# A change to a kernel

A Trainium2 kernel in raw Bass. Each change is traced through the code before it is run; then its result is given, and at the end why.

## The inputs

From the reference program:

~~~python
kernel_name = 'mk_gps_d2_gnn_r16_a26f34'
~~~

The reference program's inputs, by name, type and shape:

~~~text
x: float32 [3125, 256]
src: int32 [100000]
dst: int32 [100000]
edge_weight: float32 [100000]
L0_gnn_W_self: float32 [256, 256]
L0_gnn_W_neighbor: float32 [256, 256]
L0_gnn_bias: float32 [256]
L0_mix_W_qkv: float32 [256, 768]
L0_mix_b_qkv: float32 [768]
L0_mix_W_out: float32 [256, 256]
L0_mix_b_out: float32 [256]
L0_ffn_W1: float32 [256, 1024]
L0_ffn_b1: float32 [1024]
L0_ffn_Wg: float32 [1024, 8]
L0_ffn_bg: float32 [8]
L0_ffn_Wd: float32 [8, 1024, 256]
L0_ffn_bd: float32 [8, 256]
L1_gnn_weight: float32 [256, 256]
L1_gnn_bias: float32 [256]
L1_mix_Wq: float32 [256, 256]
L1_mix_bq: float32 [256]
L1_mix_Wk: float32 [256, 256]
L1_mix_bk: float32 [256]
L1_mix_Wv: float32 [256, 256]
L1_mix_bv: float32 [256]
L1_mix_Wo: float32 [256, 256]
L1_mix_bo: float32 [256]
L1_mix_W1: float32 [256, 1024]
L1_mix_b1: float32 [1024]
L1_mix_W2: float32 [1024, 256]
L1_mix_b2: float32 [256]
L1_mix_ln1_g: float32 [256]
L1_mix_ln1_b: float32 [256]
L1_mix_ln2_g: float32 [256]
L1_mix_ln2_b: float32 [256]
L1_ffn_Wg: float32 [256, 8]
L1_ffn_bg: float32 [8]
L1_ffn_W1: float32 [8, 256, 512]
L1_ffn_b1: float32 [8, 512]
L1_ffn_W2: float32 [8, 512, 256]
L1_ffn_b2: float32 [8, 256]
~~~

## The kernel

This version passes the check below. Parts that the changes do not touch are left out, as marked.

~~~python
import math
from contextlib import ExitStack
import concourse.bass as bass
from concourse import mybir
F32 = mybir.dt.float32
BF16 = mybir.dt.bfloat16
I32 = mybir.dt.int32
ALU = mybir.AluOpType
ACT = mybir.ActivationFunctionType
AX = mybir.AxisListType
N, E, D = 3125, 100000, 256
B = 125
NB = N // B
# ... lines 14 to 17 left out
CH = GS * GR
GL = 2
NTP = NT + CH + 1
MAXT = NT - CH + 1
H0, E0 = 1024, 8
# ... lines 23 to 28 left out
G = 5
NS = NB // G
HALVES = ((0, 3 * B), (3 * B, G * B))
# ... lines 32 to 38 stand in the diff
AP = 4
ALL = tuple(range(GR))
LO, HI = ALL[:GR // 2], ALL[GR // 2:]
MID = {"rows": ((0, LO),), "heads": ((0, HI),), "norm": ((1, LO),), "hidden": ((1, HI),),
# ... lines 43 to 45 left out
ds = bass.ds
def take(eng, sem, n=1):
    eng.wait_ge(sem, n)
    eng.sem_clear(sem)
class Chain:
    def __init__(self, eng, sem):
        self.eng, self.sem, self.n = eng, sem, 0
# ... lines 53 to 56 left out
    def restart(self):
        if self.n:
            self.eng.sem_clear(self.sem)
        self.n = 0
def program(nc, a, out):
    ctx = ExitStack()
    with ctx:
        def sb(name, shape, dt=F32):
            return ctx.enter_context(nc.sbuf_tensor(name, shape, dt))
        def sem(name):
            return ctx.enter_context(nc.semaphore(name))
        def pair(name):
            return [sem(name + "0"), sem(name + "1")]
        banks = [ctx.enter_context(nc.psum_tensor(f"bank{i}", [128, 512], F32)) for i in range(8)]
        ps_agg, ps_kv = banks[0], banks[7]
        ps_t, ps_h, ps_y = banks[1:3], banks[3:5], banks[5:7]
        ps_u = (banks[3], banks[4], banks[2], banks[7])
        feat0 = nc.dram_tensor("feat0", (N, D), F32).ap()
        feat1 = nc.dram_tensor("feat1", (N, D), F32).ap()
        rows_a = nc.dram_tensor("rows_a", (N, 2 * D), F32).ap()
        rows_b = nc.dram_tensor("rows_b", (N, 3 * D), F32).ap()
# ... lines 78 to 85 stand in the diff
        block_n = nc.dram_tensor("block_n", (NB, 1), I32).ap()
        ident = sb("ident", [128, 128])
        iota = sb("iota", [B, B])
        base = sb("base", [B, NB])
        base_col = sb("base_col", [NB, 1])
# ... lines 91 to 97 stand in the diff
        zero_r = sb("zero_r", [1, 512], BF16)
        dst_f = sb("dst_f", [B, NTP])
        w_f = sb("w_f", [B, NTP])
        src_i = sb("src_i", [B, NTP], I32)
        lo_tab = sb("lo_tab", [1, NB], I32)
# ... lines 103 to 107 left out
        idx_tail = sb("idx_tail", [B, 1], I32)
# ... lines 109 to 111 left out
        w_tail = sb("w_tail", [B, 1])
# ... lines 113 to 132 stand in the diff
        w_exp = [sb(f"w_exp{i}", [128, 2 * KC * H1]) for i in range(2)]
# ... lines 134 to 146 left out
        be = sb("be", [B, 2, D])
# ... lines 148 to 151 left out
        bias0 = bias_f[:, 0:4 * D]
# ... lines 153 to 174 stand in the diff
        y_big = xg[0:B, 0:NB, 0:D]
        msg = [cut(12800 + 1280 * j, 1280).rearrange("p (i n) -> p i n", i=G) for j in range(2)]
# ... lines 177 to 183 stand in the diff
        mv = sb("mv", [B, G, 2])
# ... lines 185 to 187 left out
        cum = cut(12700, G * E0).rearrange("p (i e) -> p i e", i=G)
# ... lines 189 to 192 left out
        def scratch(rows, at, n):
            return xg[0:rows, at:at + n, :].rearrange("p a b -> p (a b)")
        e_i32 = [scratch(TR, 4 * i, 4)[:, 0:TC * B].bitcast(I32) for i in range(2)]
        e_f32 = [scratch(TR, 8 + 4 * i, 4)[:, 0:TC * B] for i in range(3)]
        dig_lo, dig_hi = (cut(2560 + i * (NT // 2), NT // 2).bitcast(BF16) for i in range(2))
        oh_lo = [cut(2560 + NT + i * (DT * B // 2), DT * B // 2).bitcast(BF16)
# ... lines 199 to 205 stand in the diff
        l_x, l_edge, l_w0, l_wh, l_l1, l_c, l_bc, l_b1 = (
            sem(n) for n in ("x_loaded", "edges_loaded", "w_mix0_loaded", "w_hid0_loaded", "w_layer1_loaded",
                             "w_c_loaded", "biases_c_loaded", "b1_loaded"))
        const_full, edge_f_full, edge_ps_full, edge_ps_free = (
# ... lines 210 to 214 left out
        deg_full, deg_free, deg_ps_full = pair("degree_onehot_full"), pair("degree_onehot_free"), sem("degree_counted")
# ... lines 216 to 226 left out
        y_dve, y_free = pair("y_ps_full"), pair("y_ps_free")
# ... lines 228 to 237 left out
        y_stored = pair("results_landed")
# ... lines 239 to 241 left out
        rowa_full, rowa_free, rowa_in, rowa_used = (
# ... lines 243 to 259 stand in the diff
        loop_done = sem("projection_loop_done")
        dve_s, act_s = sem("vector_steps"), sem("scalar_steps")
        def rows(ap, s):
            return ap[ds(s * (G * B), G * B), :].rearrange("(i p) d -> p i d", p=B)
# ... lines 264 to 269 left out
        def by_part(ap):
            return ap.rearrange("(b p) d -> p b d", p=B)
# ... lines 272 to 281 left out
        @block.sync
# ... lines 283 to 289 stand in the diff
                sp.wait_ge((rowx_free, fout_free)[layer], 16)
                sp.wait_ge(scattered, 16 * (NB * (1, 3)[layer] + 1))
                for e in range(E0):
                    n = sp.value_load(pair_tab[0:1, e:e + 1], min_val=1, max_val=MAXP)
                    with sp.Fori(0, n) as t:
                        take(sp, xin_free)
                        sp.dma_start(x_in, pair_rows(sorted_in, e, t)).then_inc(xin_full, 16)
                take(sp, xin_free)
                sp.dma_start(x_in, pair_rows(sorted_in, 0, 0)).then_inc(xin_full, 16)
# ... lines 299 to 337 left out
            def x_rows(s):
                take(sp, xa_used)
                sp.dma_start(y, rows(feat0, s)).then_inc(xa_in, 16)
                sp.dma_start(x1, rows(a["x"], s)).then_inc(xa_in, 16)
# ... lines 342 to 357 stand in the diff
            with sp.Fori(0, NS) as s:
                take(sp, rowa_used)
                sp.dma_start(row_a, rows(rows_a, s)).then_inc(rowa_in, 16)
                take(sp, aggs_ready)
                sp.dma_start(agg_s[:, :, 0:D], rows(agg_rows0, s)).then_inc(rowa_in, 16)
# ... lines 363 to 373 stand in the diff
            sp.dma_start(w_h[:, :, :], wview(a["L1_mix_W1"])).then_inc(l_c, 16)
# ... lines 375 to 378 left out
            with sp.Fori(0, NS) as s:
                take(sp, q_full)
                sp.dma_start(rows(rows_b[:, 2 * D:3 * D], s), q1).then_inc(q_free, 16)
# ... lines 382 to 385 left out
            def nodes_in(s):
                take(sp, rowb_used)
                sp.dma_start(row_b, rows(rows_b, s)).then_inc(rowb_in, 16)
            def aggregates_in(s):
                take(sp, aggs_ready)
                take(sp, aggs_used)
# ... lines 392 to 398 stand in the diff
                nodes_in(p + 1)
                result_out(p)
# ... lines 401 to 423 stand in the diff
            chain(pool.memset(ident[:, :], 0.0))
# ... lines 425 to 431 stand in the diff
            chain(pool.affine_select(out=ident[:, :], in_=ident[:, :], compare_op=ALU.not_equal, fill=1.0,
                                     base=0, pattern=[[-1, 128]], channel_multiplier=1))
            pool.iota(iota[:, :], [[1, B]], base=0, channel_multiplier=0, allow_small_or_imprecise_dtypes=True)
            pool.iota(base[:, :], [[B, NB]], base=0, channel_multiplier=0, allow_small_or_imprecise_dtypes=True)
            chain(pool.iota(base_col[:, :], [[1, 1]], base=0, channel_multiplier=B, allow_small_or_imprecise_dtypes=True))
            pool.memset(dst_f[:, NT:], -1.0)
            pool.memset(w_f[:, NT:], 0.0)
# ... lines 439 to 445 stand in the diff
            take(pool, scratch_free)
            chain(pool.memset(xg[:, :, D:D + 1], 1.0))
            chain.restart()
            pool.wait_ge(feat0_stored, 80)
            pool.wait_ge(tables_loaded, 64)
            def indices(g):
                lo = pool.value_load(lo_tab[0:1, g % NB:g % NB + 1], min_val=0, max_val=NT - 1)
                pool.tensor_copy(idx_cur[g % 2][:, :], src_i[:, ds(lo, CH)]).then_inc(idx_full, 1)
            def gather(layer, b, feat):
# ... lines 455 to 457 left out
                for k in range(GR):
# ... lines 459 to 461 left out
                    for s in range(GS * k, GS * k + GS):
                        pool.indirect_dma_start(
                            xg[:, s, 0:D], None, feat,
                            bass.IndirectOffsetOnAxis(ap=idx_cur[g % 2][:, s:s + 1], axis=0)).then_inc(xg_full[s // GL], 16)
                with pool.Fori(0, n):
                    take(pool, tail_idx)
                    pool.indirect_dma_start(
                        xg[:, CH, 0:D], None, feat,
                        bass.IndirectOffsetOnAxis(ap=idx_tail[:, 0:1], axis=0)).then_inc(tail_full, 16)
            def expert_w(layer, e):
# ... lines 472 to 474 left out
                if layer == 0:
                    pool.dma_start(wd_sb[e % 2], a["L0_ffn_Wd"][e].rearrange("(j p) d -> p j d", p=128)).then_inc(full, 16)
                    pool.dma_start(be[:, e % 2, :], row(a["L0_ffn_bd"][e])).then_inc(full, 16)
                else:
                    pool.dma_start(w1e_sb[e % 2], wview(a["L1_ffn_W1"][e])).then_inc(full, 16)
                    pool.dma_start(w2e_sb[e % 2], a["L1_ffn_W2"][e].rearrange("(j p) d -> p j d", p=128)).then_inc(full, 16)
# ... lines 481 to 498 stand in the diff
                        expert_w(layer, e + 2)
            def scatter(n, src):
                take(pool, pos_full)
                for k in range(n):
                    for i in range(G):
                        pool.indirect_dma_start(
                            sorted_in, bass.IndirectOffsetOnAxis(ap=pos_cur[:, k, i:i + 1], axis=0),
                            src[:, i, :], None).then_inc(scattered, 16)
            def zero_tails(layer):
                take(pool, tails_known)
# ... lines 509 to 526 stand in the diff
            for e in range(2):
                expert_w(0, e)
# ... lines 529 to 546 stand in the diff
                gather(1, b, feat1)
                if b == NS:
# ... lines 549 to 563 stand in the diff
                return pe.matmul(o, w, r, start=first, stop=last, skip_group_check=not check)
            def zero(ps, cols, start, stop):
                return mm(ps[:, 0:cols], zero_w[:, :], zero_r[:, 0:cols], start, stop, False)
            def turn(ps, at, src, n=B):
                return pe.transpose(ps[:, at:at + n], src, ident[0:n, 0:n])
            def turn_rows(*srcs):
                for i in range(G):
                    take(pe, t_free[i % 2])
                    for n, src in enumerate(srcs):
                        for c in range(KC):
                            last = turn(ps_t[i % 2], B * (KC * n + c), src[:, i, 128 * c:128 * c + 128])
                    last.then_inc(t_act[i % 2], 1)
# ... lines 576 to 579 left out
            def at(k, i):
                return t4[:, k, B * i:B * i + B]
            pe.wait_ge(const_full, 1)
# ... lines 583 to 609 left out
            def aggregate(b, cols, layer, before, groups=ALL):
                landed = (b + layer * NB + 1) * (16 * GL)
                landed = landed if isinstance(landed, int) else pe.snap(landed)
                if groups[0] == 0:
                    take(pe, agg_free)
                for k in groups:
                    take(pe, oh_full[k])
                    for s in range(GS * k, GS * k + GS):
                        if s % GL == 0:
                            pe.wait_ge(xg_full[s // GL], landed)
# ... lines 620 to 623 left out
                if groups[-1] == GR - 1:
                    first = pe.value_load(cum_tab[0:1, ds(b, 1)], min_val=0, max_val=MAXT * NB)
                    n = pe.value_load(tail_n[0:1, ds(b, 1)], min_val=1, max_val=MAXT)
                    with pe.Fori(0, n) as c:
                        take(pe, tail_oh_full)
                        pe.wait_ge(tail_full, pe.snap((before + first + c + 1) * 16))
                        mm(ps_agg[0:B, 0:cols], oh[:, CH, :], xg[:, CH, 0:cols], False, False, False).then_inc(tail_free, 1)
# ... lines 631 to 653 left out
            def ranks():
# ... lines 655 to 659 left out
                mm(ps_t[0][0:B, E0 * G:E0 * G + E0], ones[0:B, :], cum[:, G - 1, :], True, True).then_inc(ps_full, 1)
            def experts(layer, w1, w2, n):
# ... lines 662 to 668 left out
                pe.wait_ge(routes_full, layer + 1)
# ... lines 670 to 672 left out
                for e in range(E0):
                    trips = pe.value_load(pair_tab[0:1, e:e + 1], min_val=1, max_val=MAXP)
                    pe.wait_ge(w_full[e % 2], loads(layer, e))
# ... lines 676 to 772 left out
            def project1(s):
                pe.wait_ge(nodes_full, s + 1)
# ... lines 775 to 839 left out
            def graph(b, plan):
# ... lines 841 to 843 left out
                for i in range(G):
                    turned(i)
                    take(pe, y_free[i % 2])
                    for c in range(KC):
                        last = mm(ps_y[i % 2][0:B, 0:D], at(c, i), wn[:, c, :], c == 0, c == 1)
# ... lines 849 to 855 stand in the diff
                beside("ranks", b, plan)
                ranks()
            with pe.Fori(0, NS - 1) as p:
# ... lines 859 to 864 left out
        def _(act):
# ... lines 866 to 891 left out
            def keep_aggregate(b, ap):
# ... lines 893 to 897 left out
                act.dma_start(ap[ds(b * B, B), :], agg_t[:, 0:cols]).then_inc(aggt_free, 16)
                chain.restart()
# ... lines 900 to 903 left out
# ... lines 904 to 914 stand in the diff
                for e in range(E0):
                    trips = act.value_load(pair_tab[0:1, e:e + 1], min_val=1, max_val=MAXP)
                    with act.Fori(0, trips):
# ... lines 918 to 925 left out
            with act.Fori(0, NS) as s:
# ... lines 927 to 937 left out
                act.activation(st[:, 3, :], st[:, 2, :], ACT.Sqrt).then_inc(act_out, 1)
# ... lines 939 to 946 left out
            def layer0(s, more):
# ... lines 948 to 959 left out
# ... lines 960 to 965 stand in the diff
# ... lines 966 to 969 left out
            with act.Fori(0, NS - 1) as s:
                layer0(s, AB)
# ... lines 972 to 979 stand in the diff
# ... lines 980 to 1013 left out
        def _(dve):
            chain = Chain(dve, dve_s)
            ts, tt, stt = dve.tensor_scalar, dve.tensor_tensor, dve.scalar_tensor_tensor
# ... lines 1017 to 1036 left out
            def norm(dst, src, g=None, beta=None):
                norm_sums(src)
                norm_rows(dst, src, g, beta)
# ... lines 1040 to 1049 left out
            dve.wait_ge(const_full, 1)
# ... lines 1051 to 1156 left out
            def tails(b, weighted):
# ... lines 1158 to 1160 left out
                with dve.Fori(0, n) as c:
                    at = nc.s_assert_within(dve.snap(lo + c + CH), 0, NTP - 1,
                                            skip_runtime_bounds_check_because="a block's last tile lies inside the table")
                    take(dve, tail_free)
                    dve.tensor_copy(idx_tail[:, :], src_i[:, ds(at, 1)]).then_inc(tail_idx, 1)
# ... lines 1166 to 1168 left out
                    if weighted:
                        ts(oh[:, CH, :], iota[:, :], dst_tail[:, 0:1], w_tail[:, 0:1],
                           ALU.is_equal, ALU.mult).then_inc(tail_oh_full, 1)
                    else:
                        ts(oh[:, CH, :], iota[:, :], dst_tail[:, 0:1], None, ALU.is_equal).then_inc(tail_oh_full, 1)
# ... lines 1174 to 1187 left out
            def attend0(s, more):
                take(dve, xa_in, 32)
                dve.sem_inc(v_full, 1)
                for i in range(G):
# ... lines 1192 to 1198 left out
                    if i < G - 1:
                        last.then_inc(y_free[i % 2], 1)
                chain(last)
                dve.sem_inc(y_free[0], 1)
# ... lines 1203 to 1245 left out
            dve.sem_inc(y_free[0], 1)
# ... lines 1247 to 1249 left out
            dve.sem_inc(y_free[1], 1)
# ... lines 1251 to 1272 left out
            def positions(s, masks):
                take(dve, ps_full)
                pr = ps_t[0][0:B, 0:E0 * G].rearrange("p (i e) -> p i e", i=G)
                chain(tt(lg[:, :, :], pr, cnt[:, :].unsqueeze(1).to_broadcast([B, G, E0]), ALU.add))
                chain(tt(cnt[:, :], cnt[:, :], ps_t[0][0:B, E0 * G:E0 * G + E0], ALU.add))
                dve.sem_inc(t_free[0], 1)
                for k, mask in enumerate(masks):
# ... lines 1280 to 1293 stand in the diff
                         pair_at[:, :].unsqueeze(1).to_broadcast([B, E0, MAXP]), ALU.is_ge))
                chain(dve.tensor_reduce(pairs_f[:, :], pair_msk[:, :, :], AX.X, ALU.add))
                chain(ts(pairs_f[:, :], pairs_f[:, :], 1.0, None, ALU.max))
                chain(dve.tensor_copy(pair_tab[:, :], pairs_f[0:1, :]))
                chain(dve.memset(before_f[:, :], 0.0))
                chain(dve.tensor_tensor_scan(before_f[:, 1:E0 + 1], ones[0:B, 0:E0], pairs_f[:, :], 0.0,
                                             ALU.mult, ALU.add))
# ... lines 1301 to 1315 stand in the diff
                    dve.wait_ge(w_full[e % 2], loads(layer, e))
# ... lines 1317 to 1335 stand in the diff
                        onehots(s * AB + AA * NS + i, True)
# ... lines 1337 to 1347 left out
                each(lambda i: tt(x1[:, i, :], ps_y[i % 2][0:B, 0:D], row_a[:, i, 0:D], ALU.add), y_dve, y_free)
                dve.sem_inc(rowx_full, 1)
                if not isinstance(s, int) or s < NS - 1:
                    dve.sem_inc(rowa_used, 1)
                hots(1)
# ... lines 1353 to 1359 stand in the diff
                degs(2)
# ... lines 1361 to 1363 left out
                chain(tt(lg[:, :, :], pg, bg_bc[:, :].unsqueeze(1).to_broadcast([B, G, 8]), ALU.add))
# ... lines 1365 to 1384 left out
                chain.restart()
            def nodes1(s):
                at = slice(G * s, G * s + G)
                h, n = h_big[:, at, :], n_big[:, at, :]
                dve.wait_ge(rowx_in, 16)
                dve.wait_ge(step_got[s], 16 * G)
                for i in range(G):
                    last = stt(out=h[:, i, :], in0=y_big[:, G * s + i, :], scalar=p_tab[:, G * s + i:G * s + i + 1],
                               in1=h[:, i, :], op0=ALU.mult, op1=ALU.add)
# ... lines 1394 to 1404 stand in the diff
                dve.memset(v1[:, :, :, 128:129], 1.0)
                for i in range(G):
                    take(dve, h_dve[i % 2])
                    tt(row_a[:, i, :], ps_h[i % 2][0:B, :], bias1[:, 0:512], ALU.add).then_inc(h_free[i % 2], 1)
                    take(dve, y_dve[i % 2])
                    last = tt(v1[:, i, :, 0:128], ps_y[i % 2][0:B, 0:D].rearrange("p (c n) -> p c n", c=2),
                              bias1[:, 2 * D:3 * D].rearrange("p (c n) -> p c n", c=2), ALU.add)
                    if i < G - 1:
# ... lines 1413 to 1418 stand in the diff
                take(dve, act_out2[1])
                chain(stt(out=ek[:, :, D:2 * D], in0=row_a[:, :, D:2 * D], scalar=0.0, in1=ek[:, :, D:2 * D],
# ... lines 1421 to 1435 left out
            take(dve, deg_ps_full)
# ... lines 1437 to 1453 stand in the diff
            dve.sem_inc(loop_done, 1)
            dve.sem_inc(rowb_used, 1)
            dve.sem_inc(fout_free, 16)
# ... lines 1457 to 1462 left out
            chain(last)
# ... lines 1464 to 1471 stand in the diff
                for j, groups in plan.get(stage, ()):
# ... lines 1473 to 1507 left out
            def graph(s, b, plan):
# ... lines 1509 to 1514 left out
                for i in range(G):
                    last = ts(agg_s[:, i, 0:D], agg_s[:, i, 0:D], rs[:, i:i + 1], None, ALU.mult)
                chain(last)
                dve.sem_inc(v_full, 1)
                for j, groups in plan.get("aggs", ()):
# ... lines 1520 to 1527 stand in the diff
                chain(stt(out=row_a[:, :, 0:D], in0=row_a[:, :, 0:D], scalar=0.0, in1=row_a[:, :, D:2 * D],
                          op0=ALU.max, op1=ALU.add))
# ... lines 1530 to 1536 stand in the diff
                pg = ps_t[0][0:B, 0:8 * G].rearrange("p (i e) -> p i e", i=G)
                chain(tt(lg[:, :, :], pg, bg_bc[:, :].unsqueeze(1).to_broadcast([B, G, 8]), ALU.add))
# ... lines 1539 to 1549 left out
            with dve.Fori(0, NS - 1) as p:
                mixer(p * AP + NQ, MID)
                graph(p, p * AP + NQ, MID)
# ... lines 1553 to 1582 stand in the diff
# ... lines 1583 to 1598 left out
~~~

## The check

Each version is built for the chip and then run in the instruction-level simulator with its race detector on. The run must end, and the outputs must be finite and agree with the reference within bounds. A version can fail by a data race, a semaphore race, a deadlock, NaN or inf, wrong values, a read of memory that it has not written, or a refusal by the build. The simulator fills memory that was never written with NaN and refuses most reads of bytes that still belong to an earlier tile.

## Change 1, to the kernel above

~~~diff
--- before.py
+++ after.py
@@ -32,7 +32,6 @@
 PT = 2 * B
 MAXP = -(-N // PT)
 CAP = N + PT
-ALLP = 2 * N // PT + E0
 DT = 20
 TAIL = G * B + PT
 AA, AB = 1, 5
@@ -78,8 +77,8 @@
         agg_rows0 = nc.dram_tensor("agg_rows0", (N, D), F32).ap()
         agg_rows1 = nc.dram_tensor("agg_rows1", (N, D + 1), F32).ap()
         rows_x = nc.dram_tensor("rows_x", (N, D), F32).ap()
-        sorted_in = nc.dram_tensor("sorted_in", (E0 * CAP, D), F32).ap()
-        sorted_out = nc.dram_tensor("sorted_out", (ALLP * PT, D), F32).ap()
+        sorted_in = nc.dram_tensor("sorted_in", (E0 * CAP, D + 1), F32).ap()
+        expert_rows = nc.dram_tensor("expert_rows", (N, D), F32).ap()
         tile_min = nc.dram_tensor("tile_min", (TR, TC), F32).ap()
         tile_max = nc.dram_tensor("tile_max", (TR, TC), F32).ap()
         block_lo = nc.dram_tensor("block_lo", (NB, 1), I32).ap()
@@ -91,7 +90,8 @@
         ones = sb("ones", [128, B])
         below = sb("below", [B, B])
         next_col = sb("next_col", [B, 1])
-        zeros = sb("zeros", [B, D])
+        pad_rows = sb("pad_rows", [B, D + 1])
+        id_tab = sb("id_tab", [B, NB])
         region = sb("region", [B, E0])
         pair_at = sb("pair_at", [B, MAXP])
         zero_w = sb("zero_w", [1, 128], BF16)
@@ -113,20 +113,15 @@
         xg = sb("xg", [B, CH + 1, D + 1])
         oh = sb("oh", [B, CH + 1, B])
         inv_out = sb("inv_out", [B, NB])
-        pos_f = sb("pos_f", [B, 2, NB])
-        pos_up = sb("pos_up", [B, 2, NB])
-        pos_out = sb("pos_out", [B, 2, NB])
-        pos_tab = sb("pos_tab", [B, 2, NB], I32)
         pos_cur = sb("pos_cur", [B, 2, G], I32)
-        pos_get = [sb(f"pos_get{j}", [B, 2, G], I32) for j in range(2)]
         p_tab = sb("p_tab", [B, NB])
-        p_cur = sb("p_cur", [B, G])
+        ids_next = sb("ids_next", [B, 2])
+        ids_cur = sb("ids_cur", [B, 2], I32)
         cnt = sb("cnt", [B, E0])
         count = sb("count", [B, E0])
         pair_msk = sb("pair_msk", [B, E0, MAXP])
         pairs_f = sb("pairs_f", [B, E0])
         before_f = sb("before_f", [B, E0 + 1])
-        shift = sb("shift", [B, E0])
         before_tab = sb("before_tab", [1, E0], I32)
         tail_tab = sb("tail_tab", [1, E0], I32)
         pair_tab = sb("pair_tab", [1, E0], I32)
@@ -153,22 +148,22 @@
         bias1 = bias_f[:, 4 * D:7 * D]
         bc = bias
         bg_bc = sb("bg_bc", [B, E0])
-        arena = sb("arena", [128, 19020])
+        arena = sb("arena", [128, 19085])
         def cut(at, n, parts=B):
             return arena[0:parts, at:at + n]
         row_a = cut(0, 2560).rearrange("p (i n) -> p i n", i=G)
         row_b = cut(2560, 3840).rearrange("p (i n) -> p i n", i=G)
-        x1, y, f_out = (cut(n, 1280).rearrange("p (i n) -> p i n", i=G) for n in (6400, 7680, 8960))
-        x_in = cut(8960, PT // B * D).rearrange("p (i n) -> p i n", i=2)
-        y_out = cut(8960 + PT // B * D, PT // B * D).rearrange("p (i n) -> p i n", i=2)
+        x1, f_out = (cut(n, 1280).rearrange("p (i n) -> p i n", i=G) for n in (6400, 8965))
+        y_ids, r_ids = (cut(n, G * (D + 1)).rearrange("p (i n) -> p i n", i=G) for n in (7680, 17800))
+        y, r_out = y_ids[:, :, 0:D], r_ids[:, :, 0:D]
+        x_in = cut(8965, PT // B * (D + 1)).rearrange("p (i n) -> p i n", i=2)
+        y_out = cut(9479, PT // B * D).rearrange("p (i n) -> p i n", i=2)
         t4 = sb("t4", [128, 2500])[:, :].rearrange("p (k n) -> p k n", k=4)
         ht = cut(12800, 5000, 128).rearrange("p (j n) -> p j n", j=8)
         ek = cut(12800, 2560).rearrange("p (i n) -> p i n", i=G)
         v1 = cut(15360, G * 258).rearrange("p (i c n) -> p i c n", i=G, c=2)
         t4f = cut(12800, 512, 128)
         bv_rows = cut(13312, 250, 128).rearrange("p (c n) -> p c n", c=2)
-        sums = [(x1, y, row_a[:, :, 0:D], f_out),
-                tuple(xg[0:B, G * k:G * k + G, 0:D] for k in range(4))]
         x_big = cut(0, 6400).rearrange("p (b d) -> p b d", b=NB)
         h_big = x_big
         n_big = cut(6400, 6400).rearrange("p (b d) -> p b d", b=NB)
@@ -177,7 +172,7 @@
         q1 = cut(2560, 1280).rearrange("p (i n) -> p i n", i=G)
         agg_t = sb("agg_t", [B, D + 1])
         b_tmp = agg_t[:, 0:D]
-        agg_s = cut(10240, G * (D + 1)).rearrange("p (i n) -> p i n", i=G)
+        agg_s = cut(10245, G * (D + 1)).rearrange("p (i n) -> p i n", i=G)
         kvf = cut(17800, 512, 128)
         st = sb("st", [B, 12, G])
         bn6 = sb("bn6", [B, G, 6])
@@ -199,7 +194,7 @@
                  .rearrange("p (l t) -> p l t", t=DT) for i in range(2)]
         oh_hi = [cut(18360 + i * (DT * NB // 2), DT * NB // 2).bitcast(BF16)
                  .rearrange("p (l t) -> p l t", t=DT) for i in range(2)]
-        iota_t = cut(8960, DT * B // 2).bitcast(BF16).rearrange("p (l t) -> p l t", t=DT)
+        iota_t = cut(8965, DT * B // 2).bitcast(BF16).rearrange("p (l t) -> p l t", t=DT)
         src_lo, src_hi = cut(2560 + NT, NT), cut(2560 + 2 * NT, NT)
         range_t = scratch(NB, 0, 16)
         t_min, t_max, t_msk, t_val, t_iot = (range_t[:, NT * i:NT * i + NT] for i in range(5))
@@ -243,17 +238,15 @@
             sem(n) for n in ("row_a_full", "row_a_stored", "row_a_loaded", "row_a_used"))
         rowb_in, rowb_used = sem("row_b_loaded"), sem("row_b_used")
         q_full, q_free, phi_full = sem("queries1_full"), sem("queries1_stored"), sem("phi_full")
-        rowx_full, rowx_free, rowx_in, rowx_used = (
-            sem(n) for n in ("resid_full", "resid_stored", "resid_loaded", "resid_used"))
+        rowx_full, rowx_free, rowx_in = sem("resid_full"), sem("resid_stored"), sem("resid_loaded")
         pos_full, scattered = sem("positions_made"), sem("rows_scattered")
-        got, got_used, sum_in = pair("results_gathered"), pair("results_used"), pair("sum_rows_loaded")
-        sum_full, sum_free = pair("sum_full"), pair("sum_stored")
-        routes_full, tails_known, tails_stored, sorted_done, out_filled = (
-            sem(n) for n in ("routes_made", "tails_known", "tails_stored", "results_stored", "results_filled"))
-        xin_full, xin_free, yout_full, yout_free = (
-            sem(n) for n in ("sorted_rows_loaded", "sorted_rows_used", "results_full", "results_out"))
+        routes_full, tails_known, tails_stored, sorted_done = (
+            sem(n) for n in ("routes_made", "tails_known", "tails_stored", "results_stored"))
+        xin_full, xin_free, yout_free = (
+            sem(n) for n in ("sorted_rows_loaded", "sorted_rows_used", "results_out"))
+        yout_full, ids_full, ids_free = pair("results_full"), sem("next_ids_full"), sem("next_ids_free")
         fout_full, fout_free = sem("f_out_full"), sem("f_out_stored")
-        nodes_full, nodes_stored = sem("nodes1_full"), sem("nodes1_stored")
+        nodes_full, nodes_stored, head_stored = sem("nodes1_full"), sem("nodes1_stored"), sem("nodes1_head_stored")
         msg_full, msg_stored = sem("messages1_full"), pair("messages1_stored")
         step_got = [sem(f"step_results_gathered{s}") for s in range(NS)]
         aggs_used = sem("step_aggs_used")
@@ -283,7 +276,7 @@
         def _(sp):
             for s in (rowa_free, rowx_free, aggt_free, q_free):
                 sp.sem_inc(s, 16)
-            for s in (xin_free, yout_free):
+            for s in (xin_free, yout_free, ids_free):
                 sp.sem_inc(s, 1)
             def sorted_rows(layer):
                 sp.wait_ge(routes_full, layer + 1)
@@ -342,16 +335,10 @@
             def keep_rows_a(s):
                 take(sp, rowa_full)
                 sp.dma_start(rows(rows_a, s), row_a).then_inc(rowa_free, 16)
-            ov = sorted_out.rearrange("(g i p) d -> g p i d", p=B, i=6)
-            def fill_results(g):
-                sp.dma_start(ov[g], zeros[:, :].unsqueeze(1).to_broadcast([B, 6, D])).then_inc(out_filled, 16)
-            sp.wait_ge(const_full, 1)
             x_rows(0)
-            for s in range(NS - 1):
+            with sp.Fori(0, NS - 1) as s:
                 x_rows(s + 1)
                 keep_rows_a(s)
-                for g in range(3 * s, min(3 * s + 3, ALLP // 3)):
-                    fill_results(g)
             keep_rows_a(NS - 1)
             take(sp, loop_done)
             sp.dma_start(b1_col[:, :], a["L0_ffn_b1"].rearrange("(j p) -> p j", p=128)).then_inc(l_b1, 16)
@@ -363,11 +350,15 @@
                 take(sp, rowx_full)
                 sp.dma_start(rows(rows_x, s), x1).then_inc(rowx_free, 16)
             sorted_rows(0)
+            take(sp, sorted_done)
             for s in range(NS):
+                sp.dma_start(y_big[:, G * s:G * s + G, :], rows(expert_rows, s)).then_inc(step_got[s], 16)
+            for s in range(NS):
+                sp.wait_ge(nodes_full, s + 1)
+                sp.dma_start(rows(rows_b[:, 0:D], s), h_big[:, G * s:G * s + G, :]).then_inc(
+                    head_stored if s < 3 else nodes_stored, 16)
                 sp.wait_ge(msg_full, s + 1)
                 sp.dma_start(rows(feat1, s), msg[s % 2]).then_inc(msg_stored[s % 2], 16)
-            sp.wait_ge(nodes_full, NS)
-            sp.dma_start(by_part(rows_b[:, 0:D]), h_big).then_inc(nodes_stored, 16)
             sp.dma_start(by_part(rows_b[:, D:2 * D]), n_big).then_inc(nodes_stored, 16)
             sp.dma_start(wn[:, :, :], wview(a["L1_gnn_weight"])).then_inc(l_c, 16)
             sp.dma_start(wo[:, :, :], wview(a["L1_mix_Wo"])).then_inc(l_c, 16)
@@ -392,7 +383,7 @@
                 sp.dma_start(agg_s[:, :, :], rows(agg_rows1, s)).then_inc(aggs_in, 16)
             def result_out(s):
                 take(sp, fout_full)
-                sp.dma_start(rows(rows_x, s), f_out).then_inc(fout_free, 16)
+                sp.dma_start(rows(out, s), f_out).then_inc(fout_free, 16)
             nodes_in(0)
             with sp.Fori(0, NS - 1) as p:
                 aggregates_in(p)
@@ -401,23 +392,6 @@
             aggregates_in(NS - 1)
             result_out(NS - 1)
             sorted_rows(1)
-            def sum_step(s, j):
-                if not (isinstance(s, int) and s < 2):
-                    take(sp, sum_full[j])
-                    sp.dma_start(rows(out, s - 2), sums[j][3]).then_inc(sum_free[j], 16)
-                sp.dma_start(sums[j][0], rows(rows_x, s)).then_inc(sum_in[j], 16)
-            take(sp, rowx_used)
-            for j in range(2):
-                sum_step(j, j)
-            with sp.Fori(1, NS // 2) as p:
-                for j in range(2):
-                    sum_step(p * 2 + j, j)
-            sum_step(NS - 1, 0)
-            for j, s in ((1, NS - 2), (0, NS - 1)):
-                take(sp, sum_full[j])
-                sp.dma_start(rows(out, s), sums[j][3]).then_inc(sum_free[j], 16)
-            for j in range(2):
-                sp.wait_ge(sum_free[j], 16)
         @block.gpsimd
         def _(pool):
             chain = Chain(pool, pool_s)
@@ -425,7 +399,9 @@
             pool.memset(zero_w[:, :], 0.0)
             pool.memset(zero_r[:, :], 0.0)
             pool.memset(ones[:, :], 1.0)
-            pool.memset(zeros[:, :], 0.0)
+            pool.memset(pad_rows[:, 0:D], 0.0)
+            pool.memset(pad_rows[:, D:], float(N))
+            pool.iota(id_tab[:, :], [[B, NB]], base=0, channel_multiplier=1, allow_small_or_imprecise_dtypes=True)
             pool.iota(next_col[:, :], [[1, 1]], base=1, channel_multiplier=1, allow_small_or_imprecise_dtypes=True)
             pool.iota(region[:, :], [[CAP, E0]], base=0, channel_multiplier=0, allow_small_or_imprecise_dtypes=True)
             pool.iota(pair_at[:, :], [[PT, MAXP]], base=0, channel_multiplier=0, allow_small_or_imprecise_dtypes=True)
@@ -439,7 +415,7 @@
             chain(pool.memset(src_i[:, NT:], 0))
             chain.restart()
             pool.sem_inc(const_full, 1)
-            pool.dma_start(sorted_in[0:1, :], zeros[0:1, :]).then_inc(scattered, 16)
+            pool.dma_start(sorted_in[0:1, :], pad_rows[0:1, :]).then_inc(scattered, 16)
             take(pool, scratch_free)
             pool.iota(t_iot, [[1, NT]], base=0, channel_multiplier=0,
                       allow_small_or_imprecise_dtypes=True).then_inc(tile_iota, 1)
@@ -481,18 +457,23 @@
                     pool.dma_start(be[:, e % 2, :], row(a["L1_ffn_b2"][e])).then_inc(full, 16)
             def results_out(layer, e):
                 trips = pool.value_load(pair_tab[0:1, e:e + 1], min_val=1, max_val=MAXP)
-                first = pool.value_load(before_tab[0:1, e:e + 1], min_val=e, max_val=ALLP - E0 + e)
+                first = pool.value_load(before_tab[0:1, e:e + 1], min_val=e, max_val=2 * N // PT + e)
                 with pool.Fori(0, trips) as t:
-                    take(pool, yout_full)
-                    pair = nc.s_assert_within(pool.snap(first + t), 0, ALLP - 1,
-                                              skip_runtime_bounds_check_because="ALLP pairs hold all rows")
-                    pool.dma_start(sorted_out[ds(pair * PT, PT), :].rearrange("(i p) d -> p i d", p=B),
-                                   y_out).then_inc(y_stored[layer], 16)
-                    pool.wait_ge(y_stored[layer], pool.snap((first + t + 1) * 16))
+                    for i in range(2):
+                        take(pool, yout_full[i])
+                        rows_of = bass.IndirectOffsetOnAxis(ap=ids_cur[:, i:i + 1], axis=0)
+                        if layer == 0:
+                            pool.indirect_dma_start(expert_rows, rows_of, y_out[:, i, :], None, bounds_check=N - 1,
+                                                    oob_is_err=False).then_inc(y_stored[layer], 16)
+                        else:
+                            pool.indirect_dma_start(out, rows_of, y_out[:, i, :], None, bounds_check=N - 1,
+                                                    oob_is_err=False, compute_op=ALU.add).then_inc(y_stored[layer], 16)
+                    pool.wait_ge(y_stored[layer], pool.snap((first + t + 1) * 32))
                     pool.sem_inc(yout_free, 1)
             def expert_results(layer):
                 pool.wait_ge(routes_full, layer + 1)
-                pool.wait_ge(out_filled, 16 * (ALLP // 3))
+                if layer == 1:
+                    pool.wait_ge(fout_free, 16)
                 for e in range(E0):
                     results_out(layer, e)
                     if e + 2 < E0:
@@ -509,18 +490,8 @@
                 for e in range(E0):
                     tail = pool.value_load(tail_tab[0:1, e:e + 1], min_val=CAP * e, max_val=CAP * e + N - G * B)
                     pool.dma_start(sorted_in[ds(tail, TAIL), :].rearrange("(i p) d -> p i d", p=B),
-                                   zeros[:, :].unsqueeze(1).to_broadcast([B, TAIL // B, D])).then_inc(tails_stored, 16)
+                                   pad_rows[:, :].unsqueeze(1).to_broadcast([B, TAIL // B, D + 1])).then_inc(tails_stored, 16)
                 pool.wait_ge(tails_stored, 16 * E0 * (layer + 1))
-            def collect(s, j, dsts):
-                take(pool, got_used[j])
-                n = len(dsts)
-                chain(pool.tensor_copy(pos_get[j][:, 0:n, :], pos_tab[:, 0:n, ds(s * G, G)]))
-                chain.restart()
-                for k, dst in enumerate(dsts):
-                    for i in range(G):
-                        pool.indirect_dma_start(
-                            dst[:, i, :], None, sorted_out,
-                            bass.IndirectOffsetOnAxis(ap=pos_get[j][:, k, i:i + 1], axis=0)).then_inc(got[j], 16)
             indices(0)
             for b in range(AA * NS):
                 gather(0, b, feat0)
@@ -529,18 +500,13 @@
             for b in range(AA * NS, NB):
                 gather(0, b, feat0)
                 if b >= AA * NS + AB and (b - AA * NS) % AB == 0:
-                    scatter(1, y)
-            scatter(1, y)
+                    scatter(1, y_ids)
+            scatter(1, y_ids)
             zero_tails(0)
-            scatter(1, y)
+            scatter(1, y_ids)
             pool.wait_ge(rowx_free, 16)
             pool.dma_start(h_big, by_part(rows_x)).then_inc(rowx_in, 16)
             expert_results(0)
-            take(pool, sorted_done)
-            for i in range(NB):
-                pool.indirect_dma_start(
-                    y_big[:, i, :], None, sorted_out,
-                    bass.IndirectOffsetOnAxis(ap=pos_tab[:, 0, i:i + 1], axis=0)).then_inc(step_got[i // G], 16)
             for j in range(2):
                 pool.wait_ge(msg_stored[j], 16 * ((NS + 1 - j) // 2))
             for b in range(NB):
@@ -549,15 +515,10 @@
                     for e in range(2):
                         expert_w(1, e)
                 if b > NQ + AP and (b - NQ - 1) % AP == 0:
-                    scatter(2, row_a[:, :, D:2 * D])
+                    scatter(2, r_ids)
             zero_tails(1)
-            scatter(2, row_a[:, :, D:2 * D])
+            scatter(2, r_ids)
             expert_results(1)
-            take(pool, sorted_done)
-            with pool.Fori(0, NS // 2) as p:
-                for j in range(2):
-                    collect(p * 2 + j, j, sums[j][1:3])
-            collect(NS - 1, 0, sums[0][1:3])
         @block.tensor
         def _(pe):
             def mm(o, w, r, first, last, check=True):
@@ -849,7 +810,7 @@
                     last.then_inc(y_dve[i % 2], 1)
                 beside("elu", b, plan)
                 take(pe, v_full)
-                turn_rows(row_a[:, :, D:2 * D])
+                turn_rows(r_out)
                 for i in range(G):
                     turned(i)
                 gates(lambda j, i: at(j, i), KC)
@@ -904,11 +865,14 @@
             def experts(layer, n, b):
                 def copy_pair():
                     take(act, t_act[0])
-                    act.sem_inc(xin_free, 1)
                     chain(act.activation(t4[:, 0:KC, 0:PT], ps_t[0][:, 0:KC * PT].rearrange("p (k n) -> p k n", k=KC),
                                          ACT.Copy))
                     act.sem_inc(t_free[0], 1)
                     act.sem_inc(t_full, 1)
+                    take(act, ids_free)
+                    chain(act.activation(ids_next[:, :], x_in[:, :, D], ACT.Copy))
+                    act.sem_inc(ids_full, 1)
+                    act.sem_inc(xin_free, 1)
                 act.wait_ge(routes_full, layer + 1)
                 copy_pair()
                 chain.restart()
@@ -960,6 +924,16 @@
                 if more:
                     agg(4)
                     step_ready()
+            def messages(s):
+                act.wait_ge(nodes_full, s + 1)
+                if s >= 2:
+                    act.wait_ge(msg_stored[s % 2], 16 * (s // 2))
+                for i in range(G):
+                    b = G * s + i
+                    last = act.activation(msg[s % 2][:, i, :], n_big[:, b, :], ACT.Copy, scale=inv_out[:, b:b + 1])
+                chain(last)
+                act.sem_inc(msg_full, 1)
+                chain.restart()
             def project1(s):
                 copy_turned(2)
                 for n in (1, 0):
@@ -972,8 +946,9 @@
             layer0(NS - 1, 0)
             root(inv_out[:, :])
             experts(0, J0, lambda e, j: b1_col[:, j:j + 1])
-            with act.Fori(0, NS):
+            for s in range(NS):
                 root(sd[:, :])
+                messages(s)
             with act.Fori(0, NS) as s:
                 project1(s)
             keep_aggregate(NS, agg_rows1)
@@ -1280,14 +1255,12 @@
                     chain(tt(mask, mask, lg[:, :, :], ALU.mult))
                     chain(dve.tensor_reduce(st[:, 4 + k, :], mask, AX.X, ALU.add))
                     chain(dve.tensor_copy(pos_cur[:, k, :], st[:, 4 + k, :]))
-                n = len(masks)
-                chain(dve.tensor_copy(pos_f[:, 0:n, ds(s * G, G)], st[:, 4:4 + n, :]))
                 dve.sem_inc(pos_full, 1)
             def ends():
                 chain(dve.tensor_copy(tail_tab[:, :], cnt[0:1, :]))
                 dve.sem_inc(tails_known, 1)
                 chain.restart()
-            def routes(n):
+            def routes():
                 chain(tt(count[:, :], cnt[:, :], region[:, :], ALU.subtract))
                 chain(ts(count[:, :], count[:, :], -1.0, None, ALU.add))
                 chain(tt(pair_msk[:, :, :], count[:, :].unsqueeze(2).to_broadcast([B, E0, MAXP]),
@@ -1301,15 +1274,6 @@
                 chain(dve.tensor_copy(before_tab[:, :], before_f[0:1, 0:E0]))
                 chain(dve.tensor_copy(cnt[:, :], region[:, :]))
                 dve.sem_inc(routes_full, 1)
-                chain(ts(shift[:, 1:E0], pairs_f[:, 0:E0 - 1], float(PT), -float(CAP), ALU.mult, ALU.add))
-                for e in range(1, E0):
-                    chain(ts(pos_up[:, 0:n, :], pos_f[:, 0:n, :], region[:, e:e + 1], None, ALU.is_ge))
-                    chain(ts(pos_up[:, 0:n, :], pos_up[:, 0:n, :], shift[:, e:e + 1], None, ALU.mult))
-                    if e == 1:
-                        chain(tt(pos_out[:, 0:n, :], pos_f[:, 0:n, :], pos_up[:, 0:n, :], ALU.add))
-                    else:
-                        chain(tt(pos_out[:, 0:n, :], pos_out[:, 0:n, :], pos_up[:, 0:n, :], ALU.add))
-                chain(dve.tensor_copy(pos_tab[:, 0:n, :], pos_out[:, 0:n, :]))
             def experts(layer):
                 for e in range(E0):
                     trips = dve.value_load(pair_tab[0:1, e:e + 1], min_val=1, max_val=MAXP)
@@ -1317,19 +1281,22 @@
                     chain.restart()
                     with dve.Fori(0, trips):
                         take(dve, yout_free)
+                        take(dve, ids_full)
+                        chain(dve.tensor_copy(ids_cur[:, :], ids_next[:, :]))
+                        dve.sem_inc(ids_free, 1)
                         for i in range(2):
                             take(dve, y_dve[i])
-                            last = tt(y_out[:, i, :], ps_y[i][0:B, 0:D], be[:, e % 2, :], ALU.add)
-                            if i == 0:
-                                last.then_inc(y_free[0], 1)
-                        chain(last)
-                        dve.sem_inc(y_free[1], 1)
-                        dve.sem_inc(yout_full, 1)
+                            chain(tt(y_out[:, i, :], ps_y[i][0:B, 0:D], be[:, e % 2, :], ALU.add))
+                            dve.sem_inc(y_free[i], 1)
+                            dve.sem_inc(yout_full[i], 1)
                         chain.restart()
                     dve.sem_inc(w_free[e % 2], 1)
-                take(dve, yout_free)
-                dve.sem_inc(yout_free, 1)
-                dve.sem_inc(sorted_done, 1)
+                take(dve, ids_full)
+                dve.sem_inc(ids_free, 1)
+                if layer == 0:
+                    take(dve, yout_free)
+                    dve.sem_inc(yout_free, 1)
+                    dve.sem_inc(sorted_done, 1)
             def layer0(s, more, last=False):
                 def hots(i):
                     if 0 < i < more or i == more and more and not last:
@@ -1353,7 +1320,7 @@
                 degs(1)
                 landed = s * (16 * G) + 16
                 dve.wait_ge(scattered, landed if isinstance(s, int) else dve.snap(landed))
-                dve.tensor_copy(p_cur[:, 0:1], ones[0:B, 0:1])
+                dve.tensor_copy(y_ids[:, :, D], id_tab[:, ds(s * G, G)])
                 norm(y, x1)
                 dve.sem_inc(v_full, 1)
                 hots(2)
@@ -1394,11 +1361,6 @@
                 chain(last)
                 norm(n, h)
                 dve.sem_inc(nodes_full, 1)
-                if s >= 2:
-                    dve.wait_ge(msg_stored[s % 2], 16 * (s // 2))
-                iv = inv_out[:, at].unsqueeze(2).to_broadcast([B, G, D])
-                chain(tt(msg[s % 2], n, iv, ALU.mult))
-                dve.sem_inc(msg_full, 1)
                 chain.restart()
             def project1(s):
                 take(dve, k4_used)
@@ -1413,6 +1375,8 @@
                         last.then_inc(y_free[i % 2], 1)
                 chain(last)
                 dve.sem_inc(y_free[0], 1)
+                for j in range(2):
+                    dve.wait_ge(msg_stored[j], 16 * ((NS + 1 - j) // 2))
                 for n in (1, 0):
                     chain(ts(ek[:, :, D * n:D * n + D], row_a[:, :, D * n:D * n + D], 0.0, None, ALU.min))
                     dve.sem_inc(act_in2[n], 1)
@@ -1437,17 +1401,16 @@
             chain(ts(inv_out[:, :], ps_kv[0:B, 0:NB], 1.0, None, ALU.max))
             root()
             chain(dve.reciprocal(inv_out[:, :], inv_out[:, :]))
-            routes(1)
+            routes()
             onehots(0, False)
             experts(0)
             dve.sem_inc(k4_used, 1)
             for s in range(NS):
                 nodes1(s)
-            dve.wait_ge(nodes_stored, 32)
-            for j in range(2):
-                dve.wait_ge(msg_stored[j], 16 * ((NS + 1 - j) // 2))
+            dve.wait_ge(head_stored, 48)
             with dve.Fori(0, NS) as s:
                 project1(s)
+            dve.wait_ge(nodes_stored, 48)
             take(dve, k4_used)
             take(dve, q_free, 16)
             take(dve, sums_full)
@@ -1464,8 +1427,6 @@
             chain.restart()
             tails(NS, False)
             onehots(NQ, False)
-            chain(dve.tensor_copy(p_cur[:, 0:1], ones[0:B, 0:1]))
-            chain.restart()
             dve.wait_ge(l_c, 16 * 7)
             dve.wait_ge(l_bc, 16 * 7)
             def beside(stage, b, plan):
@@ -1520,8 +1481,6 @@
                     onehots(b + j + 1, False, groups)
                 each(lambda i: tt(row_a[:, i, 0:D], ps_y[i % 2][0:B, 0:D], bc[:, 0, :], ALU.add), y_dve, y_free)
                 dve.sem_inc(aggs_used, 1)
-                landed = s * (32 * G) + 16 * (NB + 1)
-                dve.wait_ge(scattered, landed if isinstance(s, int) else dve.snap(landed))
                 chain(ts(row_a[:, :, D:2 * D], row_a[:, :, 0:D], 0.0, None, ALU.min))
                 dve.sem_inc(act_in, 1)
                 take(dve, act_out)
@@ -1530,7 +1489,10 @@
                 take(dve, fout_free, 16)
                 chain(stt(out=f_out, in0=row_a[:, :, 0:D], scalar=-1.0, in1=x1, op0=ALU.add, op1=ALU.add))
                 dve.sem_inc(fout_full, 1)
-                norm(row_a[:, :, D:2 * D], f_out)
+                landed = s * (32 * G) + 16 * (NB + 1)
+                dve.wait_ge(scattered, landed if isinstance(s, int) else dve.snap(landed))
+                dve.tensor_copy(r_ids[:, :, D], id_tab[:, ds(s * G, G)])
+                norm(r_out, f_out)
                 dve.sem_inc(v_full, 1)
                 beside("elu", b, plan)
                 take(dve, ps_full)
@@ -1553,30 +1515,8 @@
             ends()
             mixer(NB - NL, LAST)
             graph(NS - 1, NB - NL, LAST)
-            routes(2)
+            routes()
             experts(1)
-            dve.sem_inc(rowx_used, 1)
-            for j in range(2):
-                dve.sem_inc(got_used[j], 1)
-            def sum_step(p, j, first, last):
-                resid, one, two, o = sums[j]
-                take(dve, sum_in[j], 16)
-                if not first:
-                    take(dve, sum_free[j], 16)
-                landed = (p + 1) * (32 * G)
-                dve.wait_ge(got[j], landed if isinstance(p, int) else dve.snap(landed))
-                chain(tt(o, resid, one, ALU.add))
-                chain(tt(o, o, two, ALU.add))
-                dve.sem_inc(sum_full[j], 1)
-                if not last:
-                    dve.sem_inc(got_used[j], 1)
-                chain.restart()
-            for j in range(2):
-                sum_step(0, j, True, False)
-            with dve.Fori(1, NS // 2) as p:
-                for j in range(2):
-                    sum_step(p, j, False, False)
-            sum_step(NS // 2, 0, False, True)
 _NAMES = """x src dst edge_weight L0_gnn_W_self L0_gnn_W_neighbor L0_gnn_bias L0_mix_W_qkv L0_mix_b_qkv
 L0_mix_W_out L0_mix_b_out L0_ffn_W1 L0_ffn_b1 L0_ffn_Wg L0_ffn_bg L0_ffn_Wd L0_ffn_bd L1_gnn_weight
 L1_gnn_bias L1_mix_Wq L1_mix_bq L1_mix_Wk L1_mix_bk L1_mix_Wv L1_mix_bv L1_mix_Wo L1_mix_bo L1_mix_W1
~~~

### Trace

1. The diff, hunk by hunk.
- Constants: `ALLP` goes.
- DRAM: `sorted_in` becomes D + 1 wide; `sorted_out` is replaced by `expert_rows` (N, D).
- SBUF: `zeros` becomes `pad_rows` [B, 257]; `id_tab`, `ids_next`, `ids_cur` are added; the `pos_*` tables, `p_cur` and `shift` go.
- Arena: 19085 columns; `y_ids`, `r_ids`, `x_in`, `y_out`, `f_out`, `agg_s`, `iota_t` move.
- Semaphores: `got`, `got_used`, `sum_*`, `out_filled`, `rowx_used` go; `yout_full` becomes a pair; `ids_full`, `ids_free`, `head_stored` are new.
- SP: result filling goes; five loads of `y_big` from `expert_rows` on `step_got`; per-step stores of `h_big`; `result_out` writes `out`; the final sum goes.
- Pool: pad rows and ids; `results_out` scatters by row id, accumulating into `out` in layer 1; the layer 0 gather from `sorted_out` goes; `collect` goes.
- PE: `turn_rows(r_out)`.
- ACT: `copy_pair` copies ids; new `messages(s)`.
- DVE: `positions`, `routes`, `experts`, `layer0`, `nodes1`, `project1`, `graph` are edited; `sum_step` goes.

2. Arena bounds. `x1` is 6400..7680. `y_ids` is 7680 + 5*257 = 8965. `f_out` is 8965..10245. `agg_s` is 10245..11530. `x_in` is 8965..9479, `y_out` is 9479..9991, both inside `f_out`. `r_ids` is 17800..19085, equal to the arena's end. `iota_t` ends at 10215. `y_ids` and `x_in` do not overlap. `r_ids` covers `kvf` at 17800..18312; the readers of `kvf` are left out, so whether it is dead by layer 1 is not settled here. Space: +260 bytes for the arena and about 100 for `id_tab`, against more than 800 removed with the `pos_*` tables, so there is no growth.

3. Pad rows. Is every row read from `sorted_in` given an id? `zero_tails` writes TAIL = 625 + 250 = 875 rows from `cnt`, with `pad_rows` column D = 3125. The last step adds at most 625 rows, so a full pair of 250 stays covered. Id 3125 exceeds `bounds_check=N - 1` = 3124 and `oob_is_err=False`, so it is dropped. `pad_rows` is written before `const_full`, on the Pool queue that also uses it. The real ids come from `y_ids[:, :, D]` and `id_tab`, whose entry is 125*b + p, exact in fp32. The plain `dve.tensor_copy` of the ids follows the wait on `scattered`, and the chained steps of `norm` and `positions` follow it on the same in-order queue before `pos_full`. Coverage closes.

4. Id handshake. SP gives `ids_free` 1. ACT's first `copy_pair` takes it, copies `x_in[:, :, D]`, gives `ids_full` 1, then `xin_free`. A DVE trip takes `yout_free`, takes `ids_full`, writes `ids_cur`, gives `ids_free` 1. Copies number trips + 1 because SP loads one extra pair; DVE takes the extra one by `take(dve, ids_full)` after the loops and gives `ids_free` back. Layer 1 starts at 1 again. Could `ids_cur` be overwritten under a scatter? Pool gives `yout_free` only after `pool.wait_ge(y_stored[layer], ... * 32)`, and two scatters of 16 make 32 per trip. With `first` = 0, t = 0 it needs 32; at the last pair, at most 33, it needs 1056. The handshake closes.

5. Accumulating into `out`. The Trainium skill's DMA page warns that an accumulate beside another access of the same bytes can lose a write, and that an index repeated in one DMA loses an addend. One expert holds each node once, so the two scatters of a pair name different valid rows; successive pairs are separated by the wait above. The base rows: Pool waits for `routes_full` at 2, which DVE raises after the last `take(dve, fout_free, 16)`, and then `fout_free` at 16 can only be the final `result_out`. The order with the plain stores closes.

6. Layer 0 results. Top-1 routing gives each node one row, so all 3125 rows of `expert_rows` are written. DVE's last `take(dve, yout_free)` precedes `sorted_done`, and SP takes `sorted_done` before reading. The data order is right.

7. The count on `step_got`. Before, Pool ran `for i in range(NB)` and incremented `step_got[i // G]` by 16 for each block: five gathers per step, 80. That block is removed. The new producer is `for s in range(NS): sp.dma_start(y_big[:, G * s:G * s + G, :], rows(expert_rows, s)).then_inc(step_got[s], 16)`. Does it reach the consumer's threshold? It is one DMA per step, so `step_got[0]` ends at 16, and likewise for s = 1..4. The consumer in `nodes1` stands unchanged between two hunks: `dve.wait_ge(step_got[s], 16 * G)`, with G = 5, so 80.

8. Can another increment make up 64? The list `step_got` has a separate semaphore per step, so steps do not add together. Every printed increment is the SP line; the old Pool increments are deleted. A DMA with a completion increment of 16 adds 16 in total however many engines it uses, as the Trainium skill's DMA page has it; the three-dimensional pattern does not multiply it. The value stays at 16 and DVE stops in `nodes1(0)`.

9. What the stop holds up. `nodes_full` stays 0, so SP stops at `sp.wait_ge(nodes_full, s + 1)` after issuing its five loads. ACT stops in `root` or at `act.wait_ge(nodes_full, s + 1)`. `msg_full` never rises, so `msg_stored` stays 0 and Pool stops at its 48/32 waits. No engine can release DVE.

10. Remaining places. `head_stored` gets three stores, 48, matching `dve.wait_ge(head_stored, 48)`. `nodes_stored` gets two head stores plus `n_big`, 48, matching too. `messages(2)` needs `msg_stored[0]` at 16 and `messages(4)` needs 32, matching stores 0 and 2. DVE's waits on `msg_stored` now stand before `ek` overwrites `msg` at 12800. `v1` begins at 15360, where `msg[1]` ends. These close.

11. Weighing. The unseen `kvf` readers and the accumulate form are possibilities that come later, in layer 1. The wait of 80 on a semaphore that ends at 16 is certain on every schedule and is met at the first node step after the layer 0 experts; layer 0's new parts close before it. The forecast is a hang.

Verdict before the run: it deadlocks (chance of passing: 3 in 100).

### Result

The version deadlocked.

~~~text
DeadlockException: Deadlock detected!
simulate(): machine quiescent with 17 timeline(s) still parked — deadlock:
  core 0 I-11189: parked on SemWait { wait: SyncWait { sync_type: semaphore, id: 229, ant_name: Some("nodes1_full"), wait_mode: sem_ge_imm, wait_value: Some(1), wait_reg: None }, receive_overhead_ns: 12 }
  core 0 I-14913: parked on SemWait { wait: SyncWait { sync_type: semaphore, id: 186, ant_name: Some("act_in"), wait_mode: sem_ge_imm, wait_value: Some(1), wait_reg: None }, receive_overhead_ns: 4 }
  core 0 I-18652: parked on SemWait { wait: SyncWait { sync_type: semaphore, id: 235, ant_name: Some("step_results_gathered0"), wait_mode: sem_ge_imm, wait_value: Some(80), wait_reg: None }, receive_overhead_ns: 7 }
[cut]
~~~

## Trying a fix

Steps 7 and 8 found this. The third printed line of the message, `step_results_gathered0` with wait value 80, is the `dve.wait_ge(step_got[s], 16 * G)` for s = 0, fed by one DMA adding 16. `nodes1_full` and `act_in` wait behind it; the list is cut.

~~~diff
--- before.py
+++ after.py
@@ -1355,5 +1355,5 @@
                 h, n = h_big[:, at, :], n_big[:, at, :]
                 dve.wait_ge(rowx_in, 16)
-                dve.wait_ge(step_got[s], 16 * G)
+                dve.wait_ge(step_got[s], 16)
                 for i in range(G):
                     last = stt(out=h[:, i, :], in0=y_big[:, G * s + i, :], scalar=p_tab[:, G * s + i:G * s + i + 1],
~~~

Each `step_got[s]` receives exactly one load, so 16 is its full count and the wait still covers every byte of that step. No other printed wait keeps a count of the removed gathers, and no space changes. What remains open lies behind the hang: left-out readers of `kvf`, which `r_ids` overlaps, and the accumulating scatters into `out`. Their printed order closes, so a pass is likely. Chance of passing: 86 in 100.

The patched version failed with a data race.

~~~text
RaceCondition: Single-core race (core 0)
WRITE(dst_cur) without proper synchronization with prior op READ(dst_cur) which is DVE instruction #2079, but this WRITE is only synchronized with DVE instructions through #2078.
Prior Instruction I-19084 : DVE TensorScalarPtr out=[dt.float32@oh_set:[[4125, 125], [1, 125]]] in=[dt.float32@iota_set:[[125, 125], [1, 125]], dt.float32@dst_cur_set:[[32, 125], [1, 1]]] op0=AluOpType.is_equal reverse0=False op1=AluOpType.bypass reverse1=False apply_transpose=False is_tensor_scalar_addr=False is_scalar_tensor_tensor=False is_tensor_tensor_scan=False negate_second_output=False 
[cut]
~~~

### A second try, on top of the first

The first fault is gone; the message now shows one that the hang hid. A write of `dst_cur` is ordered only through DVE instruction #2078, while #2079, an unweighted one-hot from `iota` and `dst_cur`, still reads it. The message is cut, so the writer's line is not printed. Change 1 deleted the chained `p_cur` copy and `chain.restart()` behind `onehots(NQ, False)`. That copy, though its value was dead, likely made DVE wait until the one-hots had finished, before a left-out line writes `dst_cur` again in `mixer`. Queue order alone is not accepted. A repair needs a chained DVE step and the restart there. Resetting `cnt` to `region` once more changes no value, since `routes` left it so, and needs no tile. The printed `layer0` and `routes` cuts still leave chained steps.

~~~diff
--- before.py
+++ after.py
@@ -1428,4 +1428,6 @@
             tails(NS, False)
             onehots(NQ, False)
+            chain(dve.tensor_copy(cnt[:, :], region[:, :]))
+            chain.restart()
             dve.wait_ge(l_c, 16 * 7)
             dve.wait_ge(l_bc, 16 * 7)
~~~

The chained copy stands behind the one-hots on DVE's queue, so its wait covers their reads before the next `dst_cur` write, and the restart gives the loop over `mixer` an empty chain again. `cnt` already equals `region` there, and no printed line of another engine reads it; space is unchanged. The open risks are a different left-out writer, the `kvf` overlap and the accumulating scatters, all weaker than the fit of the deleted step. Chance of passing: 83 in 100.

The patched version passed the check.

The pass confirms that 16 on `step_got` ends the hang and that the copy with its restart removes the race. It does not test the two added lines apart, nor on a chip, where the patched version was not run. That the deleted copy held the order before `mixer` remains a guess at left-out lines. The second try's "A repair needs a chained DVE step and the restart there" is too strict: another wait that covers those reads before the write would serve as well. Its "Queue order alone is not accepted" supposes a writer on DVE, and the message as printed does not show the writer's engine. The patch cures both faults and keeps the rest of the change, at the price of a write to `cnt` that alters no value.

## Why change 1 failed

The first rule is arithmetic in the code: a wait must not ask for more than its producers add. Before the change the five gathers of a step supplied the full count. The Trainium skill's DMA page adds that a completion increment of 16 totals 16 for any engine count, so a chip would hang too (not run).

The second rule is the race detector's: here the write of `dst_cur` had to be ordered after the earlier read by a wait that covers that read or by an explicit drain. If the writer is on DVE too, queue order alone did not count for the detector; whether a chip would need the wait was not run. A step through `Chain` supplies such a wait, as far as its partly left-out code can be judged by the passing patch. Before the change the step behind `onehots(NQ, False)` was `chain(dve.tensor_copy(p_cur[:, 0:1], ones[0:B, 0:1]))`. Its value went unused, since the version without `p_cur` builds, but its wait likely covered the one-hots' reads of `dst_cur`. The `chain.restart()` after it went too; the passing patch puts a chained copy into `cnt` and a restart in their place.

The trace in hindsight. The forecast of a hang was right, by the right cause: steps 7 and 8 decided it. It did not find the second fault, which the hang hid. Step 1 notes that `p_cur` goes, but its list of DVE edits leaves out the two lines cut behind `onehots(NQ, False)`, and no later step asks what their wait had ordered.

The recounts agree: 19085 for the arena's end, 33 × 32 = 1056, `msg_stored` waits of 48 and 32, and 48 for both `head_stored` and `nodes_stored`.

Step 4's "Copies number trips + 1" rests on the left-out body of ACT's trip loop, and step 9's `root` on a left-out helper. The patched version settles for the checker the doubts on `kvf` under `r_ids` and on the accumulate into `out`, since it keeps both unchanged and passes.

To carry over. When per-block DMAs are replaced by one DMA per step, multiply the new number of DMAs by the increment and compare it with every remaining wait on that semaphore, including waits in lines between the hunks. When a chained step is deleted because its value is unused, ask also which earlier reads and writes its wait had covered.
